# A change to a kernel

A Trainium2 kernel in Tile. Each change is traced through the code before it is run; then its result is given, and at the end why.

## The inputs

The reference program's inputs, by name, type and shape:

~~~text
x: float32 [64, 256, 320]
ctx_2048: float32 [64, 77, 512]
fside_S_0: float32 [256]
L0_xattn_Wq: float32 [320, 320]
L0_xattn_Wk: float32 [320, 512]
L0_xattn_Wv: float32 [320, 512]
L0_xattn_Wk_ip: float32 [320, 512]
L0_xattn_Wv_ip: float32 [320, 512]
L0_xattn_Wo: float32 [320, 320]
L0_xattn_bo: float32 [320]
L1_xattn_W_q: float32 [320, 320]
L1_xattn_W_k: float32 [512, 320]
L1_xattn_W_v: float32 [512, 320]
L1_xattn_W_k_ip: float32 [512, 320]
L1_xattn_W_v_ip: float32 [512, 320]
L1_xattn_W_out: float32 [320, 320]
L1_xattn_b_out: float32 [320]
~~~

## The kernel

This version passes the check below. Parts that the changes do not touch are left out, as marked.

~~~python
from contextlib import ExitStack
import concourse.bass as bass
import concourse.tile as tile
from concourse import mybir
from concourse.masks import make_identity
from concourse._compat import with_exitstack
F32 = mybir.dt.float32
AF = mybir.ActivationFunctionType
ALU = mybir.AluOpType
AX = mybir.AxisListType
PSUM = bass.MemoryType.PSUM
H = 20
D = 16
C = 320
E = 512
S = 256
T = 77
NIP = 4
TT = T - NIP
P = 128
KE = E // P
# ... lines 22 to 28 stand in the diff
R0, R1 = T - M, TT - M
QR = 32
SLOTS = H + 4
UNITS = ((0, 0), (0, 1), (1, 0), (1, 1), (2, 0))
PLACES = (0, 24, 8, 32, 16)
HT = H - 4
NU = 2 * len(UNITS)
LAG = NU + 3
SCALE = D**-0.5
SEM = 0.5
EPS = 1e-12
def keep_order(tc, first):
    before = {}
    kept = {mybir.EngineType.PE, mybir.EngineType.Activation, mybir.EngineType.DVE, mybir.EngineType.Pool}
    for n, ins in enumerate(list(tc.nc.cur_bb.bb.instructions)):
        if ins.engine not in kept and not (ins.engine == mybir.EngineType.SP and n < first):
            continue
# ... lines 46 to 51 left out
        before[ins.engine] = ins
@with_exitstack
def tile_two_cross_attentions(ctx: ExitStack, tc: tile.TileContext, a: dict, out: bass.AP):
    nc = tc.nc
    x_in, c_in, cip_in = a["x"], a["ctx"], a["ctx_ip"]
    NB = x_in.shape[1] // S
    NP = NB // 2
    S2 = 2 * S
    const = ctx.enter_context(tc.tile_pool(name="const", bufs=1))
    big = ctx.enter_context(tc.tile_pool(name="big", bufs=2))
    sp = ctx.enter_context(tc.tile_pool(name="sp", bufs=2))
    small = ctx.enter_context(tc.tile_pool(name="small", bufs=4))
    psc = ctx.enter_context(tc.tile_pool(name="psc", bufs=1, space=PSUM))
    dram = ctx.enter_context(tc.tile_pool(name="dram", bufs=1, space=bass.MemoryType.DRAM))
    ptr = ctx.enter_context(tc.tile_pool(name="ptr", bufs=2, space=PSUM))
    pms = ctx.enter_context(tc.tile_pool(name="pms", bufs=2, space=PSUM))
    def load_chan(name, queue):
        w = const.tile([P, 4, C], F32, tag=name, name=name)
        nc.vector.memset(w[HALF:, 2, :], 0.0)
        nc.vector.memset(w[:HALF, 3, :], 0.0)
        queue.dma_start(w[:, :2, :], a[name][: 2 * P, :].rearrange("(i p) c -> p i c", p=P))
        for b in range(2):
# ... lines 74 to 85 stand in the diff
        queue.dma_start(w, a[name].rearrange("(k p) c -> p k c", p=P))
        return w
    def load_bias(name, queue):
        w = const.tile([P, 3], F32, tag=name, name=name)
        queue.dma_start(w[:, :2], a[name][: 2 * P, :].rearrange("(i p) o -> p (i o)", p=P))
        for b in range(2):
            queue.dma_start(w[b * HALF : (b + 1) * HALF, 2:], a[name][2 * P :, :])
        return w
    cts, xts = {}, {}
    def load_context(p):
        ct = cts[p] = big.tile([P, KE, 2, T], F32, tag="ct", name=f"ct{p}")
        nc.sync.dma_start(
# ... lines 98 to 106 stand in the diff
            queue.dma_start(last[b * HALF : (b + 1) * HALF, :], x_in[2 * P :, t0 + b * S : t0 + (b + 1) * S])
    wv, wq, wo, bo = [None] * 2, [None] * 2, [None] * 2, [None] * 2
    cfs = {}
    def load_rows(i):
        r0 = i * P
        n = min(P, NB * T - r0)
        cf = cfs[i] = sp.tile([P, KE, P], F32, tag="cf", name=f"cf{i}")
        nc.sync.dma_start(cf[:, :, :n], c_in[:, r0 : r0 + n].rearrange("(k p) t -> p k t", p=P))
    def key_columns(l, c0, c1):
        return a[f"wk{l}"].rearrange("(k p) c -> p k c", p=P)[:, :, c0:c1]
    wk = [const.tile([P, KE, 2 * P], F32, tag=f"wk{l}", name=f"wk{l}") for l in range(2)]
    wk_last = const.tile([P, KE, P], F32, tag="wk_last", name="wk_last")
    nc.sync.dma_start(wk[0][:, :, :P], key_columns(0, 0, P))
    load_context(0)
    nc.sync.dma_start(wk[0][:, :, P:], key_columns(0, P, 2 * P))
    for l in range(2):
        nc.sync.dma_start(wk_last[:, :, l * HALF : (l + 1) * HALF], key_columns(l, 2 * P, C))
    wq[0] = load_chan("wq0", nc.scalar)
    load_x(0, nc.scalar)
    load_rows(0)
    wv[0], wv[1] = load_ctx_weight("wv0", nc.sync), load_ctx_weight("wv1", nc.sync)
    load_rows(1)
# ... lines 129 to 136 stand in the diff
        if g == 1:
            queue.dma_start(cip, cip_in.rearrange("(k p) t -> p k t", p=P))
            load_ctx_weight("wkip1", queue, wkip)
        elif g == 3:
            load_ctx_weight("wvip1", queue, wvip)
        elif g == 5:
            wo[0], bo[0] = load_out("wo0", queue), load_bias("bo0", queue)
        elif g == 6:
            wq[1] = load_chan("wq1", queue)
        elif g == 8:
            wo[1], bo[1] = load_out("wo1", queue), load_bias("bo1", queue)
            queue.dma_start(smask, a["smask"])
    ident = const.tile([P, P], F32, tag="ident", name="ident")
    make_identity(nc, ident)
    ones = const.tile([P, P], F32, tag="ones", name="ones")
    nc.vector.memset(ones, 1.0)
    def blocks(name, rows, n, width):
        m = const.tile([P, n], F32, tag=name, name=name)
        nc.gpsimd.memset(m, 1.0)
        nc.gpsimd.affine_select(
            out=m[:rows], in_=m[:rows], pattern=[[-width, n]], compare_op=ALU.is_ge,
            fill=0.0, base=0, channel_multiplier=1,
        )
        nc.gpsimd.affine_select(
            out=m[:rows], in_=m[:rows], pattern=[[width, n]], compare_op=ALU.is_ge,
# ... lines 162 to 164 left out
    head_mask = blocks("head_mask", P, 8, D)
    for n in (4, 2):
        nc.gpsimd.tensor_add(head_mask[:, :n], head_mask[:, :n], head_mask[:, n : 2 * n])
    ip_mask = blocks("ip_mask", H * NIP, H, NIP)
    half = blocks("half", P, 2, M)
    rest0 = blocks("rest0", 8 * R0, 8, R0)
    rest1 = const.tile([P, 4, 2], F32, tag="rest1", name="rest1")
    nc.gpsimd.memset(rest1, 1.0)
    for sign in (1, -1):
        nc.gpsimd.affine_select(
            out=rest1, in_=rest1, pattern=[[-sign * QR, 4], [-sign * R1, 2]], compare_op=ALU.is_ge,
            fill=0.0, base=0 if sign > 0 else R1 - 1, channel_multiplier=sign,
# ... lines 177 to 180 left out
    gv = [const.tile([P, 3, 4, GV], F32, tag=f"gv{b}", name=f"gv{b}") for b in range(2)]
    gr = [const.tile([P, 3, 2, GR], F32, tag=f"gr{b}", name=f"gr{b}") for b in range(2)]
# ... lines 183 to 188 left out
    v_rest = [const.tile([P, C], F32, tag=f"v_rest{b}", name=f"v_rest{b}") for b in range(2)]
    g_rest = [const.tile([P, R0], F32, tag=f"g_rest{b}", name=f"g_rest{b}") for b in range(2)]
    for t in (*v_rest, *g_rest):
        nc.vector.memset(t, 0.0)
    parts1 = [const.tile([P, 5, 2, M], F32, tag=f"parts1{i}", name=f"parts1{i}") for i in range(3)]
    for t in parts1:
        nc.vector.memset(t[:, 4], 0.0)
    vip_rows = dram.tile([NIP * NB, C], F32, tag="vip_rows", name="vip_rows")
    v_rows = {}
    kipT = const.tile([P, 3, NIP * NB], F32, tag="kipT", name="kipT")
    rip = const.tile([P, NIP * NB], F32, tag="rip", name="rip")
    def image_keys(i):
        ps = pms.tile([P, 512], F32, tag="ms", name=f"kip_ps{i}")
        for k in range(KE):
            for r0, r1 in ((0, P),) if i < 2 else ((0, HALF), (HALF, P)):
                nc.tensor.matmul(
                    ps[r0:r1, : NIP * NB], wkip[:, k, i * P : min((i + 1) * P, C)], cip[:, k, :],
                    start=(k == 0), stop=(k == KE - 1),
                )
        nc.scalar.copy(kipT[:, i, :], ps[:, : NIP * NB])
    def image_rows():
        for r0 in range(0, NIP * NB, P):
            n = min(P, NIP * NB - r0)
            ps = pms.tile([P, 512], F32, tag="ms", name=f"vip_ps{r0}")
            for k in range(KE):
                nc.tensor.matmul(
                    ps[:n, :C], cip[:, k, r0 : r0 + n], wvip[:, k, :], start=(k == 0), stop=(k == KE - 1)
                )
            rows = small.tile([P, C], F32, tag="vm", name=f"vip_rows{r0}", bufs=1)
            nc.scalar.copy(rows[:n], ps[:n, :C])
            nc.sync.dma_start(vip_rows[r0 : r0 + n, :], rows[:n])
    def image_norms():
        sq = wkip.rearrange("p k c -> p (k c)")[:, : KE * NIP * NB].rearrange("p (k t) -> p k t", k=KE)
        nc.vector.tensor_mul(sq, cip, cip)
        ps = pms.tile([P, 512], F32, tag="ms", name="ss_ps")
        for k in range(KE):
            nc.tensor.matmul(ps[:, : NIP * NB], ones, sq[:, k, :], start=(k == 0), stop=(k == KE - 1))
        nc.vector.tensor_scalar_max(rip, ps[:, : NIP * NB], EPS * EPS)
        nc.scalar.activation(rip, rip, AF.Sqrt)
        nc.vector.reciprocal(rip, rip)
    kTs, kbds, qs, vips, aTs = {}, {}, {}, {}, {}
    def keys(l, p, i):
        nt = (T, TT)[l]
        if i == 0:
            kTs[l] = big.tile([P, 2, 2, T], F32, tag=f"kT{l}", name=f"kT{l}_{p}", bufs=1)
        ps = pms.tile([P, 512], F32, tag="ms", name=f"k_ps{l}_{p}_{i}")
        pv = ps[:, : 2 * nt].rearrange("p (b t) -> p b t", b=2)
        for k in range(KE):
            nc.tensor.matmul(
                pv, wk[l][:, k, i * P : (i + 1) * P], cts[p][:, k, :, :nt], start=(k == 0), stop=(k == KE - 1)
            )
        nc.scalar.copy(kTs[l][:, i, :, :nt], pv)
    def last_keys(p):
        ps = pms.tile([P, 512], F32, tag="ms", name=f"kl_ps{p}")
        pv = ps[:, : 2 * T].rearrange("p (b t) -> p b t", b=2)
        for k in range(KE):
            nc.tensor.matmul(pv, wk_last[:, k, :], cts[p][:, k], start=(k == 0), stop=(k == KE - 1))
        for l in range(2):
            nt = (T, TT)[l]
# ... lines 248 to 256 left out
    def keys_by_head(l, p, b):
# ... lines 258 to 265 left out
    def value_rows(i, l):
        n = min(P, NB * T - i * P)
        if l == 0:
            stage[i] = sp.tile([P, 2, C], F32, tag="vs", name=f"vs{i}", bufs=1)
        ps = pms.tile([P, 512], F32, tag="ms", name=f"v_ps{l}_{i}")
        for k in range(KE):
            nc.tensor.matmul(ps[:n, :C], cfs[i][:, k, :n], wv[l][:, k, :], start=(k == 0), stop=(k == KE - 1))
        nc.scalar.copy(stage[i][:n, l, :], ps[:n, :C])
        if l:
            v_rows[i] = dram.tile([P, 2, C], F32, tag="v_rows", name=f"v_rows{i}", bufs=8)
            nc.sync.dma_start(v_rows[i][:n], stage[i][:n])
            if (i + 2) * P < NB * T:
                load_rows(i + 2)
    def from_rows(to, l, p, b, t0, t1):
        r0 = (2 * p + b) * T
        at, end = r0 + t0, r0 + t1
        while at < end:
            i, r = divmod(at, P)
            n = min(P - r, end - at)
            o = at - r0 - t0
            nc.sync.dma_start(to[o : o + n, :], v_rows[i][r : r + n, l, :])
            at += n
    v0s = {}
    fetched = {}
    def values(l, p, b):
        nt = (T, TT)[l]
        rem = nt - M
        vm = small.tile([P, C], F32, tag="vm", name=f"vm{l}_{p}_{b}", bufs=1)
        vr = v_rest[b] if l else small.tile([8 * rem, C], F32, tag="vr", name=f"vr{p}_{b}", bufs=1)
        for e in range(2):
            from_rows(vm[e * M : (e + 1) * M, :], l, p, b, 0, M)
        for i in range(8):
            r = i // 2 * QR + i % 2 * rem if l else i * rem
            from_rows(vr[r : r + rem, :], l, p, b, M, nt)
        fetched[l] = (vm, vr)
    def place_values(l, p, b):
        rem = (T, TT)[l] - M
        vm, vr = fetched[l]
        if l:
            for j in range(2):
                rows = slice(j * M, (j + 1) * M)
                for part in range(2):
                    nc.gpsimd.tensor_copy(
                        gv[b][rows, part, :, T : T + D].rearrange("p (e a) d -> p e a d", e=2),
                        vm[rows, 8 * D * part : 8 * D * (part + 1)].rearrange(
# ... lines 311 to 313 left out
                nc.gpsimd.tensor_copy(
                    gv[b][rows, 2, :, T : T + D].rearrange("p (e a) d -> p e a d", e=2),
                    vm[rows, HT * D + j * QR : HT * D + (j + 1) * QR]
                    .rearrange("p (e d) -> p e d", e=2).unsqueeze(2).broadcast_to([M, 2, 2, D]),
                )
            for r in range(4):
                rows = slice(r * QR, (r + 1) * QR)
                full = [QR, 2, 2, D]
                nc.gpsimd.tensor_tensor(
                    gr[b][rows, :2, :, T - M : T - M + D],
                    vr[rows, : HT * D].rearrange("p (i r e d) -> p r i e d", i=2, r=4, e=2)[:, r],
                    rest1[rows].unsqueeze(1).unsqueeze(3).broadcast_to(full), ALU.mult,
                )
                c0 = HT * D + r % 2 * QR
                nc.gpsimd.tensor_tensor(
                    gr[b][rows, 2, :, T - M : T - M + D], vr[rows, c0 : c0 + QR].rearrange("p (e d) -> p e d", e=2),
                    rest1[rows].unsqueeze(2).broadcast_to([QR, 2, D]), ALU.mult,
                )
            return
        v0, vr0 = v0s[b] = (
            small.tile([P, H // 2, 2, D], F32, tag="v0", name=f"v0_{p}_{b}", bufs=2),
            small.tile([8 * rem, SLOTS, D], F32, tag="vr0", name=f"vr0_{p}_{b}", bufs=2),
        )
        nc.gpsimd.tensor_tensor(
            v0, vm.rearrange("p (j e d) -> p j e d", e=2, d=D),
            half.unsqueeze(1).unsqueeze(3).broadcast_to([P, H // 2, 2, D]), ALU.mult,
        )
        n = 8 * rem
        v = vr[:n].rearrange("p (h d) -> p h d", d=D)
        nc.gpsimd.tensor_tensor(
            vr0[:, :16].rearrange("p (i g) d -> p i g d", g=8),
            v[:, :16].rearrange("p (i g) d -> p i g d", g=8),
            rest0[:n].unsqueeze(1).unsqueeze(3).broadcast_to([n, 2, 8, D]), ALU.mult,
        )
        nc.gpsimd.tensor_tensor(
            vr0[:, 16:].rearrange("p (i g) d -> p i g d", g=4),
            v[:, 16:].unsqueeze(1).broadcast_to([n, 2, 4, D]),
            rest0[:n].rearrange("p (i g) -> p i g", g=4).unsqueeze(3).broadcast_to([n, 2, 4, D]), ALU.mult,
        )
    def image_values(p, b):
        n, r0 = H * NIP, (2 * p + b) * NIP
        vip = vips[p, b] = big.tile([n, C], F32, tag="vip", name=f"vip{p}_{b}", bufs=3)
        for h in range(H):
            nc.sync.dma_start(vip[h * NIP : (h + 1) * NIP, :], vip_rows[r0 : r0 + NIP, :])
    def place_image_values(p, b):
        n, vip = H * NIP, vips[p, b]
        v = vip.rearrange("p (h d) -> p h d", d=D)
        nc.gpsimd.tensor_tensor(v, v, ip_mask[:n].unsqueeze(2).broadcast_to([n, H, D]), ALU.mult)
    grams = {}
    def gram(p, b):
        ct = cts[p]
        ps = pms.tile([P, 512], F32, tag="ms", name=f"g_ps{p}_{b}")
        for k in range(KE):
            nc.tensor.matmul(ps[:TT, :T], ct[:, k, b, :TT], ct[:, k, b, :], start=(k == 0), stop=(k == KE - 1))
        r = rip[:TT, (2 * p + b) * NIP : (2 * p + b + 1) * NIP]
# ... lines 369 to 376 stand in the diff
        gx = g_rest[b]
        for i in range(8):
            r0 = i // 2 * QR + i % 2 * R1
            nc.sync.dma_start(gx[r0 : r0 + R1, :], rows[M:TT, :])
        grams[b] = g
    def place_gram(b):
        g, gx = grams[b], g_rest[b]
        nc.gpsimd.tensor_copy(
            gv[b][:, :, :, :T], g.unsqueeze(1).unsqueeze(1).broadcast_to([P, 3, 4, T])
        )
        full = [P, 3, 2, R0]
        nc.gpsimd.tensor_tensor(
# ... lines 389 to 394 stand in the diff
        if m < 2:
            q = qs[l, p, m] = big.tile([P, S2], F32, tag=f"q{l}{m}", name=f"q{l}_{p}_{m}", bufs=1)
            c = slice(m * P, (m + 1) * P)
            for i in range(2):
                nc.tensor.matmul(ps, wq[l][:, i, c], main[:, i, :], start=(i == 0), stop=False)
            for b in range(2):
                nc.tensor.matmul(ps[:, b * S : (b + 1) * S], wq[l][:, 2 + b, c], last, start=False, stop=(b == 1))
            nc.scalar.copy(q, ps)
            return
        to = [ps[s * HALF : (s + 1) * HALF, :S].rearrange("p (b t) -> p b t", b=2) for s in range(2)]
        for i in range(2):
            for s in range(2):
                nc.tensor.matmul(
                    to[s], wq[l][:, i, C - HALF :],
                    main[:, i, :].rearrange("p (b s t) -> p b s t", b=2, s=2)[:, :, s, :],
                    start=(i == 0), stop=False,
                )
        for b in range(2):
            for s in range(2):
                nc.tensor.matmul(
                    to[s][:, b, :], wq[l][:, 2 + b, C - HALF :], last[:, s * P : (s + 1) * P],
                    start=False, stop=(b == 1),
# ... lines 417 to 442 stand in the diff
    ws, pts = {}, {}
    def eight(t, u):
        return t[:, PLACES[u] : PLACES[u] + 8].rearrange("p (r e) ... -> p r e ...", e=2)
    SEM0 = 4 * T
    def scores(ps, start, stop, l, p, b, u):
        part, s = UNITS[u]
        q, kbd, t0 = qs[l, p, part], kbds[l, b], b * S + s * P
        for r in range(4):
            rows = slice(r * QR, (r + 1) * QR)
            nc.tensor.matmul(
                ps[:, r, 2 * T * l : 2 * T * (l + 1)], q[rows, b, :] if part == 2 else q[rows, t0 : t0 + P],
                kbd[rows, part].rearrange("p e t -> p (e t)"), start=start, stop=stop,
            )
    def shifted(ps, l, p, b, u):
        nt = (T, TT)[l]
        name = f"{l}_{p}_{b}{u}"
        if l and u == 0:
            stats[p, b] = (
                small.tile([P, 2 * H, NIP], F32, tag="att", name=f"att{p}_{b}", bufs=3),
                big.tile([P, 2 * H, NIP + D + 1], F32, tag="sums", name=f"sums{p}_{b}", bufs=3),
                small.tile([P, 2 * H], F32, tag="nrm", name=f"nrm{p}_{b}", bufs=3),
            )
        sc = ps[:, :, 2 * T * l : 2 * T * (l + 1)].rearrange("p r (e t) -> p r e t", t=T)
        mx = small.tile([P, 4, 2], F32, tag="mx", name=f"mx{name}")
        nc.vector.tensor_reduce(mx, sc[:, :, :, :nt], AX.X, ALU.max)
        w = ws[l] = sp.tile([P, 4, 2, T], F32, tag=f"w{l}", name=f"w{name}", bufs=2 - l)
        nc.vector.tensor_tensor(
            w, sc, mx.unsqueeze(3).broadcast_to([P, 4, 2, T]), ALU.subtract
        )
    def exponential(l, g, p, b, u):
# ... lines 473 to 477 left out
        nc.scalar.activation(two[:, :4].rearrange("p (e a) j t -> p (a j) e t", e=2), w[:, :, :, :M], AF.Exp, scale=SCALE)
        nc.scalar.activation(
            rests(two), w[:, :, :, M:TT], AF.Exp, scale=SCALE
        )
        nc.gpsimd.tensor_copy(eight(stats[p, b][0], u), w[:, :, :, TT:])
    def rests(two):
        r = two[:, 4].rearrange("p j (a c) -> p (j a) c", c=QR)
        return r[:, :, : 2 * R1].rearrange("p r (e t) -> p r e t", e=2)
    def normalize(g):
# ... lines 487 to 492 left out
        for t0, t1 in ((0, M), (M, T)):
            nc.gpsimd.tensor_tensor(
                two[:, 8 * t0 : 8 * t1].rearrange("p (h t) -> p h t", h=8), w[:, :, t0:t1],
                sm.unsqueeze(2).broadcast_to([P, 8, t1 - t0]), ALU.mult,
            )
    def transposed(l, p, b, u, w):
        n = P if l else 8 * R0
        part, s = UNITS[u]
        flat = w.rearrange("p i j t -> p (i j t)") if l else w
        ps = ptr.tile([P, 4, P], F32, tag="tr", name=f"tr{l}_{p}_{b}{u}")
        pr = ptr.tile([P, 4, P], F32, tag="tr", name=f"rtr{l}_{p}_{b}{u}")
        for i in range(4):
            nc.tensor.transpose(ps[:, i, :], flat[:, i * P : (i + 1) * P], ident)
        nc.tensor.transpose(pr[:n, 0, :], flat[:, 4 * P : 4 * P + n], ident)
        if l:
            pts[1] = (
                sp.tile([P, 4, P], F32, tag="pt1", name=f"pt1_{p}_{b}_{u}"),
                sp.tile([n, P], F32, tag="pr1", name=f"pr1_{p}_{b}_{u}"),
            )
            nc.scalar.copy(pts[1][0], ps)
            nc.scalar.copy(pts[1][1], pr[:n, 0, :])
            return
        if s == 0:
            pts[0, part] = (
                sp.tile([P, 4, S], F32, tag="pt0", name=f"pt0_{p}_{b}_{part}", bufs=3),
                sp.tile([n, S], F32, tag="pr0", name=f"pr0_{p}_{b}_{part}", bufs=3),
            )
        pt, rt = pts[0, part]
        if part == 2:
            nc.scalar.copy(
                pt[:, :2, :].rearrange("p l (s t) -> p s l t", s=2), ps.rearrange("p (s l) t -> p s l t", s=2)
            )
        else:
            nc.scalar.copy(pt[:, :, s * P : (s + 1) * P], ps)
        nc.scalar.copy(rt[:, s * P : (s + 1) * P], pr[:n, 0, :])
    def semantics(ps, start, stop, p, b, u, rows):
        part, _ = UNITS[u]
        pt, rt = rows
        for i in range(4):
            for j in range(2):
                half_rows = slice(j * M, (j + 1) * M)
                at = SEM0 + i // 2 * GV
                nc.tensor.matmul(
                    ps[:, i % 2 * 2 + j, at : at + GV], pt[half_rows, i, :], gv[b][half_rows, part, i, :],
                    start=start and i < 2, stop=False,
                )
        for r in range(4):
            quarter = slice(r * QR, (r + 1) * QR)
            nc.tensor.matmul(
                ps[:, r, SEM0 : SEM0 + 2 * GV].rearrange("p (e d) -> p e d", d=GV)[:, :, M:],
                rt[quarter, :], gr[b][quarter, part], start=False, stop=stop,
            )
    def by_block(ps):
        return ps[:, :, SEM0 : SEM0 + 2 * GV].rearrange("p r (e t) -> p r e t", t=GV)
    def weighted(ps, p, b, u, w):
        sm = by_block(ps)
        prod = sp.tile([P, 4, 2, TT], F32, tag="prod", name=f"prod{p}_{b}{u}", bufs=1)
        nc.vector.tensor_tensor(
            prod[:, :, :, :M], sm[:, :, :, :M], w[:, :4].rearrange("p (e a) j t -> p (a j) e t", e=2), ALU.mult
        )
        nc.vector.tensor_tensor(prod[:, :, :, M:], sm[:, :, :, M:TT], rests(w), ALU.mult)
# ... lines 554 to 590 stand in the diff
        nc.vector.reciprocal(rec, sums[:, :, NIP + D])
        an = big.tile([P, 2, H, D], F32, tag="an", name=f"an{p}_{b}", bufs=1)
        by_head(an, sums[:, :, NIP : NIP + D], rec)
        return an
# ... lines 595 to 607 stand in the diff
        for s, h0, at in ((0, 0, 0), (1, HT, H), (1, 0, H + 4)):
            m = H if s == 0 else H - HT if h0 else HT
            nc.gpsimd.tensor_tensor(
                to[:, s, h0 : h0 + m], t[:, at : at + m],
                factor[:, at : at + m].unsqueeze(2).broadcast_to([P, m, n]), ALU.mult,
            )
    nums = {}
    full = [P, 2 * H, NIP]
    least = {}
    def image_least(p, b):
        total = stats[p, b][1][:, :, NIP + D]
        t = least[p, b] = small.tile([P, 2 * H], F32, tag="least", name=f"least{p}_{b}", bufs=1)
        nc.gpsimd.tensor_mul(t, total, total)
    def image_squares(p, b):
        r = stats[p, b][2]
        nc.vector.scalar_tensor_tensor(r, least[p, b], EPS * EPS, r, ALU.mult, ALU.max)
# ... lines 624 to 627 left out
    def image_scores(p, b):
        att, sums, r = stats[p, b]
        num = nums[p, b] = small.tile(full, F32, tag="num", name=f"num{p}_{b}", bufs=2)
        nc.vector.reciprocal(r, r)
        nc.gpsimd.tensor_mul(num, sums[:, :, :NIP], r.unsqueeze(2).broadcast_to(full))
        nc.gpsimd.tensor_add(num, num, att)
    def image_shifted(p, b):
        num = nums[p, b]
        most = small.tile([P, 2 * H], F32, tag="most", name=f"most{p}_{b}", bufs=1)
# ... lines 637 to 640 left out
    def image_weights(p, b):
        num = nums[p, b]
        m = small.tile([P, 2, H], F32, tag="imx", name=f"imx{p}_{b}", bufs=1)
# ... lines 644 to 646 left out
        nc.gpsimd.tensor_mul(m, m, smask.unsqueeze(2).broadcast_to([P, 2, H]))
        to = weights[p, b] = small.tile([P, 2, H, NIP], F32, tag="iw", name=f"iw{p}_{b}", bufs=2)
        by_head(to, num, r)
    weights = {}
    def image_transposed(p):
        n = H * NIP
        ps = ptr.tile([P, 4, P], F32, tag="tr", name=f"itr{p}")
        for b in range(2):
            w = weights[p, b].rearrange("p s h t -> p s (h t)")
            for s in range(2):
                nc.tensor.transpose(ps[:n, 2 * b + s, :], w[:, s], ident)
        wT = big.tile([n, S2], F32, tag="iwT", name=f"iwT{p}", bufs=1)
        nc.scalar.copy(wT, ps[:n].rearrange("p j t -> p (j t)"))
        return wT
    def image_attend(p):
        wT = made["wT"]
        both = [pms.tile([P, 512], F32, tag="ms", name=f"ipv{p}_{i}") for i in range(2)]
        for b in range(2):
# ... lines 665 to 701 stand in the diff
            if p == 0:
# ... lines 703 to 722 stand in the diff
            add(1, p, place_values, 0, p, 1)
# ... lines 724 to 775 stand in the diff
    rows_todo, made_rows = [], [0, 1]
    def unit(g):
        return (g // NU, g % NU // len(UNITS), g % len(UNITS)) if 0 <= g < NP * NU else None
    for i in range(2):
# ... lines 780 to 791 stand in the diff
        now = [unit(g), unit(g - LAG)]
# ... lines 793 to 798 stand in the diff
            if before1:
                todo.append((semantics, (*before1[:3], before1[4])))
            for l in range(2):
                if now[l]:
# ... lines 803 to 813 stand in the diff
            new1 = (*last1, pts[1])
        if now[0]:
            exponential(0, g, *now[0])
        if before1:
            prod = weighted(ps, *before1[:4])
        for fn, args in first:
            fn(*args)
        if last0:
            transposed(0, *last0)
        ends = before1 and before1[2] == len(UNITS) - 1
        if before1:
            nc.scalar.copy(eight(stats[before1[:2]][1], before1[2]), by_block(ps)[:, :, :, TT:])
            if ends:
                image_least(*before1[:2])
        if now[1]:
            exponential(1, g, *now[1])
        for fn, args in later.pop(g, ()):
            fn(*args)
        if now[0]:
            normalize(g)
        if before1:
            q, b, u = before1[:3]
            nc.vector.tensor_reduce(eight(stats[q, b][2], u), prod, AX.X, ALU.add)
            if ends:
                image_squares(q, b)
                made["an"] = text_output(q, b)
# ... lines 840 to 842 left out
        for fn, args in second:
            fn(*args)
        if last0:
            q, b, u, _ = last0
            if u == 1:
                attend(q, b, (0,))
            elif u == len(UNITS) - 1:
                attend(q, b, (1, 2))
        for fn, args in third:
            fn(*args)
        if ends:
            image_norm(*before1[:2])
        last0 = (*now[0], ws[0]) if now[0] else None
        before1 = new1
        last1 = (*now[1], ws[1]) if now[1] else None
    keep_order(tc, in_order)
def kernel(**inputs):
# ... lines 860 to 865 left out
    ip_rows = given["ctx_2048"][:, TT:, :].reshape(nb * NIP, E)
    def padded(w):
        rows = np.zeros((H, PAD, C), w.dtype)
        rows[:, :D] = w.reshape(H, D, C)
        return rows.reshape(CP, C)
    laid = {
        "x": given["x"].reshape(nb * S, C).T,
        "ctx": ctx_rows.T,
        "ctx_ip": ip_rows.T,
        "smask": given["fside_S_0"].reshape(S // P, P).T,
# ... lines 876 to 879 left out
        "bo0": given["L0_xattn_bo"].reshape(C, 1),
# ... lines 881 to 886 left out
        "bo1": given["L1_xattn_b_out"].reshape(C, 1),
# ... lines 888 to 896 left out
    out = nc.dram_tensor("out_0_dram", (C, nb * S), F32, kind="ExternalOutput").ap()
# ... lines 898 to 901 left out
    return np.ascontiguousarray(got.T).reshape(nb, S, C)
~~~

## The check

Each version is built for the chip and then run in the instruction-level simulator with its race detector on. The run must end, and the outputs must be finite and agree with the reference within bounds. A version can fail by a data race, a semaphore race, a deadlock, NaN or inf, wrong values, a read of memory that it has not written, or a refusal by the build. The simulator fills memory that was never written with NaN and refuses most reads of bytes that still belong to an earlier tile. Tile gives a tile its slot at its first write; tiles of one tag take their slots in the order in which the code first writes them, while other ready work may be reordered; a deadlock over slots is found when the kernel is built.

## Change 1, to the kernel above

~~~diff
--- before.py
+++ after.py
@@ -22,7 +22,6 @@
 PAD = 32
 CP = H * PAD
 HALF = 64
-CH = (0, 128, 192)
 GV = T + D + 1
 M = 64
 GR = GV - M
@@ -74,12 +73,14 @@
             queue.dma_start(w[b * HALF : (b + 1) * HALF, 2 + b, :], a[name][2 * P :, :])
         return w
     def load_out(name, queue):
-        w = const.tile([P, 3, C], F32, tag=name, name=name)
-        nc.vector.memset(w[:HALF, 2, :], 0.0)
+        w = const.tile([P, 4, C], F32, tag=name, name=name)
+        nc.vector.memset(w[HALF:, 2, :], 0.0)
+        nc.vector.memset(w[:HALF, 3, :], 0.0)
         rows = a[name].rearrange("(h d) c -> h d c", d=PAD)[:, :D, :]
-        for i in range(3):
-            n = min(8, H - 8 * i)
-            queue.dma_start(w[P - n * D :, i, :], rows[8 * i : 8 * i + n])
+        for i in range(2):
+            queue.dma_start(w[:, i, :], rows[8 * i : 8 * i + 8])
+        for b in range(2):
+            queue.dma_start(w[b * HALF : (b + 1) * HALF, 2 + b, :], rows[HT:])
         return w
     def load_ctx_weight(name, queue, into=None):
         w = const.tile([P, KE, C], F32, tag=name, name=name) if into is None else into
@@ -98,9 +99,11 @@
             ct.rearrange("p k b t -> p k (b t)"),
             c_in[:, 2 * p * T : 2 * (p + 1) * T].rearrange("(k p) t -> p k t", p=P),
         )
+    def channels(tag, name, bufs):
+        t = big.tile([P, 2 * S2 + S], F32, tag=tag, name=name, bufs=bufs)
+        return t[:, : 2 * S2].rearrange("p (i t) -> p i t", i=2), t[:, 2 * S2 :]
     def load_x(p, queue=nc.sync):
-        xt = big.tile([P, 2 * S2 + S], F32, tag="x", name=f"x{p}", bufs=4)
-        main, last = xts[p] = xt[:, : 2 * S2].rearrange("p (i t) -> p i t", i=2), xt[:, 2 * S2 :]
+        main, last = xts[p] = channels("x", f"x{p}", 4)
         t0 = p * S2
         queue.dma_start(main, x_in[: 2 * P, t0 : t0 + S2].rearrange("(i p) t -> p i t", p=P))
         for b in range(2):
@@ -129,8 +132,8 @@
     nc.sync.dma_start(wk[1], key_columns(1, 0, 2 * P))
     wkip = big.tile([P, KE, C], F32, tag="x", name="wkip", bufs=4)
     wvip = big.tile([P, KE, C], F32, tag="x", name="wvip", bufs=4)
-    cip = big.tile([P, 3, S2], F32, tag="aT1", name="cip", bufs=1)
-    cip = cip.rearrange("p i t -> p (i t)")[:, : KE * NIP * NB].rearrange("p (k t) -> p k t", k=KE)
+    cip = big.tile([P, 2 * S2 + S], F32, tag="aT1", name="cip", bufs=1)
+    cip = cip[:, : KE * NIP * NB].rearrange("p (k t) -> p k t", k=KE)
     smask = const.tile([P, 2], F32, tag="smask", name="smask")
     def load_more(g):
         queue = nc.sync
@@ -369,8 +372,8 @@
         g = small.tile([P, T], F32, tag="gram", name=f"gram{p}_{b}", bufs=2)
         rows = small.tile([TT, R0], F32, tag="gram_rest", name=f"gram_rest{p}_{b}", bufs=2)
         nc.scalar.copy(g[:M, :M], ps[:M, :M])
-        nc.scalar.copy(rows[:, :R1], ps[:TT, M:TT])
-        nc.vector.tensor_mul(rows[:, R1:], ps[:TT, TT:T], r)
+        nc.scalar.copy(rows, ps[:TT, M:T])
+        nc.gpsimd.tensor_mul(rows[:, R1:], rows[:, R1:], r)
         nc.gpsimd.tensor_scalar_mul(g[:M, M:TT], rows[:M, :R1], 2.0)
         nc.gpsimd.tensor_copy(g[:M, TT:], rows[:M, R1:])
         nc.sync.dma_start(g[M:, :], g[:M, :])
@@ -389,6 +392,27 @@
             gr[b][:, :, :, :R0], gx.unsqueeze(1).unsqueeze(1).broadcast_to(full),
             rest1.unsqueeze(1).unsqueeze(3).broadcast_to(full), ALU.mult,
         )
+    def halves(name, w, src):
+        main, last = src
+        ps = [pms.tile([P, 2, S], F32, tag="ms", name=f"{name}_{b}") for b in range(2)]
+        for k in range(2):
+            for m in range(2):
+                for b in range(2):
+                    nc.tensor.matmul(
+                        ps[b][:, m, :], w[:, k, m * P : (m + 1) * P], main[:, k, b * S : (b + 1) * S],
+                        start=(k == 0 and m == 0), stop=False,
+                    )
+        def rest():
+            for m in range(2):
+                for b in range(2):
+                    rows = slice(b * HALF, (b + 1) * HALF)
+                    nc.tensor.matmul(
+                        ps[b][:, m, :], w[rows, 2 + b, m * P : (m + 1) * P], last[rows, :],
+                        start=False, stop=(m == 1),
+                    )
+            return ps
+        return rest
+    held = {}
     def queries(l, p, m):
         main, last = xts[p]
         ps = pms.tile([P, 512], F32, tag="ms", name=f"q_ps{l}_{p}_{m}")
@@ -417,26 +441,40 @@
                 )
         q = qs[l, p, 2] = big.tile([P, 2, P], F32, tag=f"q{l}2", name=f"q{l}_{p}_2", bufs=1)
         nc.scalar.copy(q.rearrange("p b t -> p (b t)"), ps[:, :S])
-    def project(l, p, m):
-        aT, (main, last) = aTs[l, p], xts[p]
-        ps = pms.tile([P, 512], F32, tag="ms", name=f"o_ps{l}_{p}_{m}")
-        c0, t0 = m * P, p * S2
-        if m < 2:
-            to, ps = main[:, m, :], ps
-            for k in range(3):
-                nc.tensor.matmul(ps, wo[l][:, k, c0 : c0 + P], aT[:, k, :], start=(k == 0), stop=(k == 2))
-        else:
-            to, ps = last, ps[:, :S]
-            for k in range(3):
+    def first_queries(p):
+        rest = halves(f"q_ps0_{p}", wq[0], xts[p])
+        def end():
+            ps = rest()
+            q = big.tile([P, 2, S2], F32, tag="q0", name=f"q0_{p}")
+            for m in range(2):
+                qs[0, p, m] = q[:, m, :]
+            return [lambda b=b: nc.scalar.copy(q[:, :, b * S : (b + 1) * S], ps[b]) for b in range(2)]
+        held["q"] = end
+    def project(l, p):
+        rest = halves(f"o_ps{l}_{p}", wo[l], aTs[l, p])
+        def end():
+            ps = rest()
+            def out_of(m):
+                to = xts[p][0][:, m, :]
                 for b in range(2):
-                    nc.tensor.matmul(
-                        ps[b * HALF : (b + 1) * HALF, :], wo[l][:, k, c0:], aT[:, k, b * S : (b + 1) * S],
-                        start=(k == 0), stop=(k == 2),
-                    )
-        nc.vector.scalar_tensor_tensor(to, ps, bo[l][:, m : m + 1], to, ALU.add, ALU.add)
-        if l and m < 2:
-            nc.sync.dma_start(out[c0 : c0 + P, t0 : t0 + S2], to)
-        elif l:
+                    t = to[:, b * S : (b + 1) * S]
+                    nc.vector.scalar_tensor_tensor(t, ps[b][:, m, :], bo[l][:, m : m + 1], t, ALU.add, ALU.add)
+                if l:
+                    nc.sync.dma_start(out[m * P : (m + 1) * P, p * S2 : (p + 1) * S2], to)
+            return [lambda m=m: out_of(m) for m in range(2)]
+        held["o"] = end
+    def project_last(l, p):
+        (main, last), to = aTs[l, p], xts[p][1]
+        ps = pms.tile([P, 512], F32, tag="ms", name=f"o_ps{l}_{p}_2")[:, :S]
+        c0, t0 = 2 * P, p * S2
+        for k in range(3):
+            for b in range(2):
+                nc.tensor.matmul(
+                    ps[b * HALF : (b + 1) * HALF, :], wo[l][:, k + b * (k == 2), c0:],
+                    main[:, k, b * S : (b + 1) * S] if k < 2 else last, start=(k == 0), stop=(k == 2),
+                )
+        nc.vector.scalar_tensor_tensor(to, ps, bo[l][:, 2:], to, ALU.add, ALU.add)
+        if l:
             for b in range(2):
                 nc.sync.dma_start(out[c0:, t0 + b * S : t0 + (b + 1) * S], to[b * HALF : (b + 1) * HALF, :])
     stats = {}
@@ -554,37 +592,31 @@
         return prod
     def attend(p, b, parts):
         if (0, p) not in aTs:
-            aTs[0, p] = big.tile([P, 3, S2], F32, tag="aT0", name=f"aT0_{p}", bufs=1)
-        ps = pms.tile([P, 512], F32, tag="ms", name=f"pv{p}_{b}_{parts[0]}")
+            aTs[0, p] = channels("aT0", f"aT0_{p}", 1)
+        ps = pms.tile([P, 2, S], F32, tag="ms", name=f"pv{p}_{b}_{parts[0]}")
         vm, vr = v0s[b]
-        for n, i in enumerate(parts):
-            pairs = range(CH[i] // PAD, CH[i] // PAD + 4)
-            def place(j, t0=0, nt=S):
-                return ps[j * PAD : (j + 1) * PAD, n * S + t0 : n * S + t0 + nt]
-            for j, pair in enumerate(pairs):
+        for n, part in enumerate(parts):
+            pairs = [4 * part + j for j in range(4 if part < 2 else 2)]
+            at = [(j + 2 * b * (part == 2)) * PAD for j in range(len(pairs))]
+            for r, pair in zip(at, pairs):
                 nc.tensor.matmul(
-                    place(j), vm[:, pair].rearrange("p e d -> p (e d)"), pts[0, pair // 4][0][:, pair % 4, :],
-                    start=(n == 0), stop=False,
-                )
-            for s in range(2):
-                for j, pair in enumerate(pairs):
-                    if pair >= 8:
-                        s0 = 2 * pair + 4 * s
-                        nc.tensor.matmul(
-                            place(j, s * P, P), vr[:, s0 : s0 + 2].rearrange("p e d -> p (e d)"),
-                            pts[0, 2][1][:, :P], start=False,
-                            stop=(n == len(parts) - 1 and s == 1),
-                        )
-                    elif s == 0:
-                        nc.tensor.matmul(
-                            place(j), vr[:, 2 * pair : 2 * pair + 2].rearrange("p e d -> p (e d)"),
-                            pts[0, pair // 4][1], start=False, stop=(n == len(parts) - 1),
-                        )
-        n = len(parts)
-        nc.scalar.copy(
-            aTs[0, p][:, parts[0] : parts[0] + n, b * S : (b + 1) * S],
-            ps[:, : n * S].rearrange("p (n t) -> p n t", n=n),
-        )
+                    ps[r : r + PAD, n, :], vm[:, pair].rearrange("p e d -> p (e d)"),
+                    pts[0, part][0][:, pair % 4, :], start=(n == 0), stop=False,
+                )
+            for s in range(1 if part < 2 else 2):
+                for r, pair in zip(at, pairs):
+                    s0 = 2 * pair + 4 * s
+                    stop = s == 1 or (part < 2 and (len(parts) == 1 or r not in range(2 * b * PAD, (2 * b + 2) * PAD)))
+                    t = slice(s * P, (s + 1) * P) if part == 2 else slice(0, S)
+                    nc.tensor.matmul(
+                        ps[r : r + PAD, n, t], vr[:, s0 : s0 + 2].rearrange("p e d -> p (e d)"),
+                        pts[0, part][1][:, : t.stop - t.start], start=False, stop=stop,
+                    )
+        main, last = aTs[0, p]
+        t, rows = slice(b * S, (b + 1) * S), slice(b * HALF, (b + 1) * HALF)
+        nc.scalar.copy(main[:, parts[0], t], ps[:, 0, :])
+        if len(parts) == 2:
+            nc.scalar.copy(last[rows, :], ps[rows, 1, :])
     def text_output(p, b):
         sums = stats[p, b][1]
         rec = small.tile([P, 2 * H], F32, tag="rec", name=f"rec{p}_{b}", bufs=2)
@@ -595,13 +627,18 @@
     def text_transposed(p, b):
         an = made["an"]
         if b == 0:
-            aTs[1, p] = big.tile([P, 3, S2], F32, tag="aT1", name=f"aT1_{p}", bufs=1)
+            aTs[1, p] = channels("aT1", f"aT1_{p}", 1)
+        main, last = aTs[1, p]
+        rows = slice(b * HALF, (b + 1) * HALF)
         for s in range(2):
             ps = ptr.tile([P, 4, P], F32, tag="tr", name=f"atr{p}_{b}{s}")
-            for i in range(3):
-                nc.tensor.transpose(ps[:, i, :], an[:, s].rearrange("p h d -> p (h d)")[:, CH[i] : CH[i] + P], ident)
+            t = an[:, s].rearrange("p h d -> p (h d)")
+            for i in range(2):
+                nc.tensor.transpose(ps[:, i, :], t[:, i * P : (i + 1) * P], ident)
+            nc.tensor.transpose(ps[: rows.stop, 2, :], t[:, C - rows.stop :], ident)
             t0 = b * S + s * P
-            nc.scalar.copy(aTs[1, p][:, :, t0 : t0 + P], ps[:, :3])
+            nc.scalar.copy(main[:, :, t0 : t0 + P], ps[:, :2])
+            nc.scalar.copy(last[rows, s * P : (s + 1) * P], ps[rows, 2, :])
     one = const.tile([P, 1], F32, tag="one", name="one")
     def by_head(to, t, factor):
         n = t.shape[2]
@@ -665,37 +702,39 @@
             for i in range(2):
                 rows = slice(i * QR, (i + 1) * QR)
                 nc.tensor.matmul(
-                    both[i][:, b * S : (b + 1) * S], vips[p, b][rows, CH[i] : CH[i] + P],
+                    both[i][:, b * S : (b + 1) * S], vips[p, b][rows, i * P : (i + 1) * P],
                     wT[rows, b * S : (b + 1) * S], start=True, stop=True,
                 )
+        def out_of(i):
+            nc.scalar.copy(t[:, i, :], both[i])
+            if i:
+                nc.gpsimd.tensor_add(aTs[1, p][0], t, aTs[1, p][0])
         t = big.tile([P, 2, S2], F32, tag="ip_out", name=f"ip_out{p}", bufs=1)
-        for i in range(2):
-            nc.scalar.copy(t[:, i, :], both[i])
-        nc.gpsimd.tensor_add(aTs[1, p][:, :2, :], t, aTs[1, p][:, :2, :])
+        return [lambda i=i: out_of(i) for i in range(2)]
     def image_attend_last(p):
-        wT = made["wT"]
+        wT, last = made["wT"], aTs[1, p][1]
         ps = pms.tile([P, 512], F32, tag="ms", name=f"ipv{p}_2")
         for b in range(2):
             nc.tensor.matmul(
-                ps[:, b * S : (b + 1) * S], vips[p, b][:, CH[2] :], wT[:, b * S : (b + 1) * S],
+                ps[b * HALF : (b + 1) * HALF, :S], vips[p, b][:, 2 * P :], wT[:, b * S : (b + 1) * S],
                 start=True, stop=True,
             )
-        last = aTs[1, p][:, 2, :]
-        nc.vector.tensor_add(last, ps, last)
+        nc.vector.tensor_add(last, ps[:, :S], last)
     made = {}
     def fillers(k, p):
-        f = ([], [], [])
+        f = ([], [], [], [])
         def add(half, q, fn, *args):
             if 0 <= q < NP:
                 f[half].append((fn, args))
         if k == 0:
             if p == 0:
-                add(0, p, queries, 0, p, 1)
                 for l in range(2):
                     add(0, p, value_rows, 0, l)
                 add(1, p, values, 0, p, 0)
             add(0, p - 1, gram, p - 1, 0)
-            add(0, p - 3, project, 1, p - 3, 2)
+            add(0, p - 3, project_last, 1, p - 3)
+            if p:
+                add(0, p, place_values, 0, p, 0)
             add(1, p - 1, values, 1, p - 1, 0)
             add(2, p - 2, text_transposed, p - 2, 0)
         elif k == 1:
@@ -703,20 +742,21 @@
                 for l in range(2):
                     add(l, p, value_rows, 1, l)
                 add(1, p, place_values, 0, p, 0)
-            add(0, p - 1, project, 0, p - 1, 0)
-            add(1, p - 1, project, 0, p - 1, 1)
+            add(0, p, queries, 0, p, 2)
+            add(1, p - 1, project, 0, p - 1)
             add(1, p - 1, place_gram, 0)
             add(1, p, keys_by_head, 0, p, 1)
+            add(1, p - 1, keys_by_head, 1, p - 1, 0)
         elif k == 2:
             if p == 0:
                 for i in range(2):
                     add(0, p, keys, 1, p, i)
-            add(0, p - 1, project, 0, p - 1, 2)
+            add(0, p - 1, project_last, 0, p - 1)
             add(1, p - 1, queries, 1, p - 1, 0)
             add(1, p - 1, place_values, 1, p - 1, 0)
             add(1, p, values, 0, p, 1)
         elif k == 3:
-            add(0, p, queries, 0, p, 2)
+            add(0, p - 1, queries, 1, p - 1, 2)
             if p == 0:
                 add(1, p, image_keys, 0)
             add(1, p - 1, queries, 1, p - 1, 1)
@@ -724,52 +764,49 @@
             add(1, p - 1, keys_by_head, 1, p - 1, 1)
             add(1, p + 1, load_x, p + 1)
         elif k == 4:
-            add(0, p + 1, load_context, p + 1)
-            add(0, p - 1, queries, 1, p - 1, 2)
             if p == 0:
                 add(1, p, image_keys, 1)
+            else:
+                add(0, p, keys, 1, p, 0)
             while len(made_rows) * P < min(NB, 2 * (p + 2)) * T:
                 rows_todo.extend((len(made_rows), l) for l in range(2))
                 made_rows.append(rows_todo[-1])
             for n in range(len(rows_todo) // 2):
                 add(1, p, value_rows, *rows_todo.pop(0))
             add(1, p - 1, gram, p - 1, 1)
+            add(1, p + 1, load_context, p + 1)
             add(1, p - 1, values, 1, p - 1, 1)
         elif k == 5:
             if p == 0:
                 add(1, p, image_keys, 2)
             else:
-                for i in range(2):
-                    add(0, p, keys, 1, p, i)
+                add(0, p, keys, 1, p, 1)
+            add(0, p + 1, keys, 0, p + 1, 0)
             add(1, p - 1, place_gram, 1)
             add(2, p - 2, text_transposed, p - 2, 1)
         elif k == 6:
-            while rows_todo:
-                add(0, p, value_rows, *rows_todo.pop(0))
-            for i in range(2):
-                add(1, p + 1, keys, 0, p + 1, i)
+            add(0, p + 1, keys, 0, p + 1, 1)
             add(1, p, place_image_keys, p)
             add(1, p - 1, place_values, 1, p - 1, 1)
             if p == 0:
-                add(1, p, image_norms)
+                add(0, p, image_norms)
+            add(1, p + 1, first_queries, p + 1)
         elif k == 7:
-            add(0, p + 1, queries, 0, p + 1, 0)
+            add(0, p + 1, last_keys, p + 1)
             add(1, p - 2, lambda: made.update(wT=image_transposed(p - 2)))
+            add(2, p - 2, image_attend_last, p - 2)
             add(1, p - 1, image_values, p - 1, 0)
             if p == 0:
                 add(1, p, image_rows)
         elif k == 8:
-            add(0, p + 1, last_keys, p + 1)
-            add(0, p - 2, image_attend_last, p - 2)
-            add(1, p + 1, queries, 0, p + 1, 1)
+            while rows_todo:
+                add(0, p, value_rows, *rows_todo.pop(0))
+            add(1, p + 1, keys_by_head, 0, p + 1, 0)
+            add(1, p - 1, image_values, p - 1, 1)
+            add(3, p - 2, lambda: held.update(i=lambda: image_attend(p - 2)))
+        else:
+            add(0, p - 2, project, 1, p - 2)
             add(1, p + 1, values, 0, p + 1, 0)
-            add(1, p - 1, image_values, p - 1, 1)
-        else:
-            add(0, p - 2, project, 1, p - 2, 0)
-            add(0, p + 1, keys_by_head, 0, p + 1, 0)
-            add(1, p - 2, project, 1, p - 2, 1)
-            add(1, p, keys_by_head, 1, p, 0)
-            add(1, p + 1, place_values, 0, p + 1, 0)
             for b in range(2):
                 add(1, p - 1, place_image_values, p - 1, b)
         return f
@@ -780,12 +817,14 @@
         keys(0, 0, i)
     last_keys(0)
     keys_by_head(0, 0, 0)
-    queries(0, 0, 0)
+    first_queries(0)
+    for fn in held.pop("q")():
+        fn()
     last0 = last1 = before1 = None
     later, early = {}, {}
     for g in range(NP * NU + LAG + 12):
         p, k = divmod(g, NU)
-        first, second, third = fillers(k, p)
+        first, second, third, begin = fillers(k, p)
         if g == NU + 3:
             in_order = len(nc.cur_bb.bb.instructions)
         load_more(g)
@@ -793,6 +832,7 @@
         ps = prod = None
         for fn, args in early.pop(g, ()):
             fn(*args)
+        drains = [fn for what in ("q", "o") if what in held for fn in held.pop(what)()]
         if now[0] or now[1] or before1:
             ps = psc.tile([P, 4, 512], F32, tag="sc", name=f"sc{g}")
             todo = []
@@ -803,11 +843,15 @@
                     todo.append((scores, (l, *now[l])))
             for n, (fn, args) in enumerate(todo):
                 fn(ps, n == 0, n == len(todo) - 1, *args)
-            for l in range(2):
-                if now[l]:
-                    shifted(ps, l, *now[l])
-        if k == 8 and 0 <= p - 2 < NP:
-            image_attend(p - 2)
+        for fn, args in begin:
+            fn(*args)
+        if "i" in held:
+            drains += held.pop("i")()
+        for fn in drains:
+            fn()
+        for l in range(2):
+            if now[l]:
+                shifted(ps, l, *now[l])
         new1 = None
         if last1:
             transposed(1, *last1)
~~~

### Trace

**1. Inventory.**
- `CH` goes. `load_out` takes `load_chan`'s layout: slots 0 and 1 full, slots 2+b holding heads 16 to 19 on 64 partitions.
- `channels` makes `[P, 1280]` tiles for tags x, aT0 and aT1. `cip` shrinks to 1280 columns.
- `gram` moves a multiply from VectorE to GpSimd.
- `halves`, `first_queries`, `project` and `held` keep two `ms` banks across an iteration. `q0` gets a two-buffer tile.
- `project_last`, `attend`, `text_transposed`, `image_attend` and `image_attend_last` use the new layout.
- `fillers` has a fourth list and a new timetable. Drains run after scores and before `shifted`.

**2. Weights and indices.** `rows[8*i:8*i+8]` is 8*16 = 128 rows, so slots 0 and 1 are fully written. `rows[HT:]` is 64 rows, written to `w[b*HALF:(b+1)*HALF, 2+b]`. The two memsets zero the other halves. For k=2, `project_last` uses `k + b*(k==2)`, slot 2 or 3, with all 128 rows of `last`. The other batch's rows meet zero weights, and both halves of `last` are finite by then. That makes the product right.

**3. `cip`.** It needs 4*4*NB = 16·NB columns, so NB ≤ 80. `image_norms` already views `wkip` (1280 columns) at that size. The smaller tile adds no restriction.

**4. Accumulation bits in `halves`.** Each `ps[b]` is 2*256 fp32, one bank. Only k=0, m=0 has `start`. Does m=1, k=0 add to stale data? The Trainium skill's PSUM page says the first flag clears the whole bank over the written quadrants, here all four. Columns 256 to 511 therefore have clear bits and are overwritten. Each later matmul adds.

**5. Row tiles in `rest`.** K=64 operands start at partition 0 for b=0 and 64 for b=1. Different row tiles in one bank would collide, but b=0 writes only `ps[0]` and b=1 only `ps[1]`. `w[rows, 2+b]` and `last[rows]` share start partitions.

**6. `attend`.** Parts (1,2): part 1 starts all four quadrants in columns 0 to 255. Part 2 uses rows 0,32 for b=0 or 64,96 for b=1, with `start=False` on clear bits in columns 256 to 511. Pairs 8 and 9 read `pt[:, 0]` and `pt[:, 1]`, the two written for part 2. Their rests use slots 16,18 and then 20,22, all below 24, as `vr0[:, 16:]` lays them out. The copy reads only `ps[rows, 1, :]`, exactly the written quadrants; no unwritten PSUM is touched.

**7. Transposes.** b=0 transposes channels 256 to 319 into partitions 0 to 63. b=1 transposes 192 to 319 into 0 to 127 and copies 64 to 127, which are channels 256 to 319. `image_attend_last` writes the same halves from `vips[...][:, 2*P:]`, 64 columns. The layouts agree.

**8. `gram`.** T-M = 13 = R0, so the copy fills `rows`. The GpSimd multiply has `[73, 4]` operands, all in SBUF, and its readers follow. Legal.

**9. Does a held pair starve `pms` (two slots)?** Holds begin at k=1 (second), k=6 (last of second) and k=9 (first).
- `attend` runs when the previous unit has u=1 or 4, so at k = 2, 7, 0 and 5: never inside a hold before the drain.
- At k=6, `image_norms` and `keys` are in `first`, ahead of the hold. At k=9 only `values` and `place_image_values` follow.
- At k=1, `value_rows(1, 1)` exists only for p=0, where `project` is skipped. The body of `keys_by_head` is left out; it already followed a `project` in that list.
- `rest()` is written at the start of the next iteration, and its reads precede `first`. At k=8 `image_attend` takes both slots with nothing held, and its copies also precede `first`.

The printed order contains no slot cycle.

**10. Query timing.** `q0` for p+1 is written at k=7 while p's is read through k=9; two buffers cover it. `q02` is written at k=1 after the k=9 read and before k=4. `q12` is written at k=3, after its last read at k=2 and before use at k=7. `queries(1, p-1, 0)` at k=2 follows the drained `project` and `project_last(0)`; L1 scores start at k=3.

**11. Keys.** `kTs[0]` is remade at k=5, after `keys_by_head(0,p,1)` at k=1. `last_keys` at k=7 precedes `keys_by_head(0,p+1,0)` at k=8. `kTs[1]` is read at k=1 and k=3, then remade at k=4. The `last_keys` storage is left out; `keys_by_head(1,p,0)` ran after `last_keys(p+1)` in the old timetable as well (k=8, then k=9). `load_context(p+1)` now follows `gram(p-1,1)`, so its slot is freed first; `keys` reads it at k=5.

**12. Values.** `vm` goes: fetch k=9, place k=0 (k=1 for p=0), fetch k=0, place k=2, fetch k=2, place, fetch k=4, place k=6. Line 723 places the third set at k=3. Leftover `value_rows` at k=8 write `v_rows` before the k=9 fetch. No fetch precedes the preceding placement.

**13. aT lifetimes.** aT0 of p-1 is last read by `project_last` at k=2 `first`; `attend` for p writes the new tile later at k=2. aT1: both text halves exist after k=5, wT at k=7 `second`, the last addition at k=7 `third`, the main addition at k=8, `project` k=9, its drain and `project_last` k=0, then the new text at k=0 `third`. `vip` (p-1,1) at k=8 follows `image_attend`. Final drain: g = 10·NP+20, below the end at 10·NP+25.

**14. Space.** wo +2560 bytes, aT -2048, q0 +4096: net +4608. Printed tiles with NB near 16 come near 191,000 of about 212,800. The kbd and exponent tiles are left out, so the total cannot be formed. This remains the main uncertainty.

**15. Forecast.** No printed line shows a fault. The riskiest new access is the held `ms` pair; the `drains = [...]` line before scores and `first` closes it. A space refusal is the only remaining doubt of weight. The version is expected to pass.

Verdict before the run: it passes the check (chance of passing: 82 in 100).

### Result

The version passed the check.

## Why change 1 passed

A near version read memory that it had not written, or went out of bounds:

~~~text
RuntimeError: Attempt to read data for sbuf tensor q0_0_210 (id: 45) accessed memory that's uninitialized
~~~

From that version to this one:

~~~diff
--- before.py
+++ after.py
@@ -819,4 +819,6 @@
     keys_by_head(0, 0, 0)
     first_queries(0)
+    for fn in held.pop("q")():
+        fn()
     last0 = last1 = before1 = None
     later, early = {}, {}
~~~

The tightest place is the first query tile. `first_queries(0)` issues only the k loop of `halves` and stores `end` in `held["q"]`; it writes no `q0`. Inside the loop, `drains = [...]` calls `end`, which issues `rest()`, names the tile and sets `qs`, but returns the copies as lambdas. `for fn in drains` runs them after the `todo` loop. At g = 0, `todo` holds `scores(0, 0, 0, 0)`, which reads `qs[0, 0, 0]`.

What keeps this right is the pair before the loop, `for fn in held.pop("q")():` and `fn()`: both copies of `q0_0` are issued ahead of the first scores.

The near version lacks exactly those two lines. There `q0_0` would be named at g = 0 and read by scores before its copies, matching the message about `q0_0_210` accessing memory that is "uninitialized". The rule applied, that a version can fail by a read of never-written memory, is in the check and the message; the order comes from the code.

Later pairs need no such lines: `first_queries(p + 1)` begins at k = 6, its copies run at k = 7, and the first scores of p + 1 come at the next k = 0. In the kernel before the change, `queries(0, 0, 0)` copied within itself.

On a chip. No chip run of this version is shown, and a pass in the simulator leaves that open.

The trace in hindsight. The forecast was right, but no step examined the prologue: step 1 leaves out the `held.pop("q")` lines and step 10 treats only p + 1, so the access that the near version breaks was never closed. Step 10 is false in "p's is read through k=9": `UNITS[4]` is `(2, 0)`, so k = 9 reads `qs[0, p, 2]`, and the `q0` tile is last read at k = 8. Two buffers cover it either way. Steps 9 and 11 lean on left-out bodies of `keys_by_head` and `last_keys`; in step 9, that the body "already followed a `project`" proves little, since the old `project` held no pair of banks. Step 14's 191,000 rests on a guessed NB. The pass settles, for this check, the doubts about space and slots.

To carry over. When a change splits a producer into a begin and a deferred copy, check the prologue too: the first consumer must be issued after that copy, not merely after the call that names the tile.
